# A change to a kernel

A Trainium2 kernel in raw Bass. Each change is traced through the code before it is run; then its result is given, and at the end why.

## The inputs

From the reference program:

~~~python
kernel_name = 'mk_adj_seq_d2_adj_r2_354db5'
~~~

The reference program's inputs, by name, type and shape:

~~~text
x: float32 [16, 512, 128]
adj: int32 [16, 512, 512]
L0_gnn_W1: float32 [128, 128]
L0_gnn_a1: float32 [256, 1]
L0_gnn_W2: float32 [128, 128]
L0_gnn_a2: float32 [256, 1]
L0_gnn_w_ff1: float32 [128, 512]
L0_gnn_b_ff1: float32 [512]
L0_gnn_w_ff2: float32 [512, 128]
L0_gnn_b_ff2: float32 [128]
L0_gnn_g_ln1: float32 [128]
L0_gnn_b_ln1: float32 [128]
L0_gnn_g_ln2: float32 [128]
L0_gnn_b_ln2: float32 [128]
L1_gnn_Wq: float32 [128, 128]
L1_gnn_bq: float32 [128]
L1_gnn_Wk: float32 [128, 128]
L1_gnn_bk: float32 [128]
L1_gnn_Wv: float32 [4, 128, 128]
L1_gnn_bv: float32 [4, 128]
L1_gnn_Wo: float32 [128, 128]
L1_gnn_bo: float32 [128]
L1_gnn_W1: float32 [128, 512]
L1_gnn_b1: float32 [512]
L1_gnn_W2: float32 [512, 128]
L1_gnn_b2: float32 [128]
L1_gnn_g1: float32 [128]
L1_gnn_beta1: float32 [128]
L1_gnn_g2: float32 [128]
L1_gnn_beta2: float32 [128]
~~~

## The kernel

This version passes the check below. Parts that the changes do not touch are left out, as marked.

~~~python
from contextlib import ExitStack
import concourse.bass as bass
from concourse import mybir
F32 = mybir.dt.float32
BF16 = mybir.dt.bfloat16
I32 = mybir.dt.int32
I8 = mybir.dt.int8
ALU = mybir.AluOpType
ACT = mybir.ActivationFunctionType
AX = mybir.AxisListType
P = 128
HEADS = 8
LN_EPS = 1e-5
# ... lines 14 to 19 left out
    def __init__(self, x, ff, rel):
        self.B, self.N, self.D = x.shape
        self.C = self.N // P
        self.F = ff
        self.FC = ff // P
        self.R = rel
        self.DH = self.D // HEADS
        assert self.D == P and self.N == 512 and self.F == 512 and self.DH == 16
def settle(eng, w):
    eng.sem_inc(w["settled"], 1)
COLUMNS = ["L0_gnn_g_ln1", "L0_gnn_b_ln1", "L0_gnn_b_ff2", "L0_gnn_g_ln2", "L0_gnn_b_ln2", "L1_gnn_bo",
           "L1_gnn_g1", "L1_gnn_beta1", "L1_gnn_b2"]
class Preparation:
    def __init__(self, nc, z, w, io, keep, sb, banks, lent):
        def sem(name):
            return keep.enter_context(nc.semaphore("prep_" + name))
        D, R = z.D, z.R
        self.nc, self.z, self.w, self.banks = nc, z, w, banks
# ... lines 38 to 42 left out
        self.rows = sb("rows", [3, NB])
# ... lines 44 to 46 left out
        self.turned, self.copied, self.mult, self.wcat_ready = sem("turned"), sem("copied"), sem("mult"), sem("wcat_ready")
# ... lines 48 to 50 left out
        raw1, raw2, a1_in, a2_in, rows = self.raw1, self.raw2, self.a1_in, self.a2_in, self.rows
# ... lines 52 to 74 left out
        for dst, src in self.late_loads:
            sp.dma_start(dst, src).then_inc(self.late_loaded, 16)
    def gpsimd(self, pool):
        ident, ident_b = self.w["ident"], self.w["ident_b"]
# ... lines 79 to 87 left out
        D, banks = self.z.D, self.banks
        for dst, src in self.loads:
# ... lines 90 to 109 left out
        D, banks, ident = self.z.D, self.banks, self.w["ident"]
# ... lines 111 to 122 left out
        D, R, w = self.z.D, self.z.R, self.w
        rows, rest, part, part2, acc = self.rows, self.rest, self.part, self.part2, self.acc
        count = [0]
        def then(ins):
            count[0] += 1
            ins.then_inc(self.chain, 1)
            dve.wait_ge(self.chain, count[0])
# ... lines 130 to 141 left out
        then(dve.scalar_tensor_tensor(out=acc[:, :], in0=part[:, :], scalar=e[0:3, 1:2], in1=acc[:, :],
                                      op0=ALU.mult, op1=ALU.add))
        then(dve.scalar_tensor_tensor(out=acc[:, :], in0=part2[:, :], scalar=e[0:3, 2:3], in1=acc[:, :],
                                      op0=ALU.mult, op1=ALU.add))
# ... lines 146 to 150 left out
        self.z, self.w, self.xs, self.codes, self.scratch, self.sem = z, w, xs, codes, scratch, sem
        H, N, C, D, R6 = HEADS, z.N, z.C, z.D, 6 * z.DH
        at = [0]
        def take(words, parts=P):
            at[0] += words
            return shared[0:parts, at[0] - words:at[0]]
        self.q_stack0 = take(H * N // 2, R6 + 2).bitcast(BF16).rearrange("p (h n) -> p h n", h=H)
        self.k_stack0 = take(H * N // 2, R6 + 2).bitcast(BF16).rearrange("p (h n) -> p h n", h=H)
        self.x_own, self.y_t = take(N), take(N)
# ... lines 160 to 192 left out
        DH = self.z.DH
# ... lines 194 to 198 left out
        sp.dma_start(self.x_own[:, :], self.xs[:, 0, :, :].rearrange("p c d -> p (c d)")).then_inc(self.sem("x_own"), 16)
# ... lines 200 to 211 left out
        D, w = self.z.D, self.w
# ... lines 213 to 220 left out
        D, DH = self.z.D, self.z.DH
# ... lines 222 to 232 left out
        R6, g, s, hh = 6 * self.z.DH, n // 16, n // 4, n % 4
# ... lines 234 to 237 left out
            pe.wait_ge(self.sem("peak_read"), n - len(banks) + 1)
# ... lines 239 to 241 left out
        g, s, hh = n // 16, n // 4, n % 4
        dve.wait_ge(self.sem("peak_ready"), n + 1)
        dve.tensor_reduce(self.top[g][:, hh, s % 4:s % 4 + 1], banks[n % len(banks)], AX.X, ALU.max,
                          negate=True).then_inc(self.sem("peak_read"), 1)
    def turn_top(self, pe, bank):
        pe.wait_ge(self.sem("peak_read"), 16)
        pe.transpose(bank[0:16, 0:P], self.top[0][:, :, :].rearrange("p h c -> p (h c)"),
                     self.w["ident"][:, :]).then_inc(self.sem("top0_done"), 1)
# ... lines 250 to 262 left out
    rows = stack[6 * 16:6 * 16 + 2, :, :].rearrange("r h n -> r (h n)")
    return eng.dma_start(rows.rearrange("r (a q) -> r a q", q=P), w["ones"][0:2, :].unsqueeze(1).to_broadcast([2, HEADS * 4, P]))
BLOCKS = 6
# ... lines 266 to 268 left out
    count, _, _, N = blocks.shape
# ... lines 270 to 272 left out
def graph_layer(nc, z, w, io, xs, codes, other, general, flagged, shared, first_qk, sem_b, keep):
    with ExitStack() as ctx:
        def sb(name, shape, dt=F32):
            return ctx.enter_context(nc.sbuf_tensor("a_" + name, shape, dt))
        def ps(name, shape, dt=F32):
            return ctx.enter_context(nc.psum_tensor("a_" + name, shape, dt))
        def sem(name):
            return keep.enter_context(nc.semaphore("a_" + name))
        B, N, D, C, FC = z.B, z.N, z.D, z.C, z.FC
# ... lines 282 to 284 left out
        x_t = sb("x_t", [P, N])
# ... lines 286 to 296 left out
        inv = [sb(f"inv{k}", [P, C]) for k in range(2)]
        y = [sb(f"y{k}", [P, C, D]) for k in range(2)]
        stats = [sb(f"stats{k}", [P, C, 6]) for k in range(2)]
        mv = [sb(f"mv{k}", [P, C, 2]) for k in range(2)]
        lnv = [sb(f"lnv{k}", [P, C]) for k in range(2)]
        rstd = [sb(f"rstd{k}", [P, C]) for k in range(2)]
        shift = sb("shift", [P, C])
        h_t = sb("h_t", [P, N])
        y1_t = sb("y1_t", [P, N])
        hid = sb("hid", [P, FC, N])
        pair = ps("pair", [P, 2, 512])
        turn = ps("turn", [P, 512])
        row = [ps(f"row{k}", [P, 512]) for k in range(2)]
        out = ps("out", [P, 512])
        mid = [ps(f"mid{k}", [P, 512]) for k in range(2)]
# ... lines 312 to 320 left out
        x_turned, x_t_ready = sem("x_turned"), sem("x_t_ready")
# ... lines 322 to 332 left out
        summed = [sem(f"summed{k}") for k in range(2)]
        stats_ready = [sem(f"stats_ready{k}") for k in range(2)]
        mv_ready = [sem(f"mv_ready{k}") for k in range(2)]
        ln_done = [sem(f"ln_done{k}") for k in range(2)]
        rstd_ready = [sem(f"rstd_ready{k}") for k in range(2)]
        shift_ready = sem("shift_ready")
        centred = [sem(f"centred{k}") for k in range(2)]
# ... lines 340 to 342 left out
        mid_done, hid_ready = sem("mid_done"), sem("hid_ready")
# ... lines 344 to 347 left out
        ctx.enter_context(nc.allow_non_contiguous_dma(reason="a few hundred values, once"))
        block = ctx.enter_context(nc.Block())
        def steps(eng, step):
            for t in range(4):
                if t == 2:
                    eng.wait_ge(prep.late_loaded, 16 * len(prep.late_loads))
                step(t, True, t >= 1, t >= 2, t >= 3, True)
            with eng.Fori(4, B - 1) as t:
                step(t, True, True, True, True, True)
            step(B - 1, True, True, True, True, False)
# ... lines 358 to 366 left out
        def _(sp):
            def load(t):
                sp.wait_ge(x_turned, t)
                settle(sp, w)
                sp.dma_start(x_in[:, :, :], io["x"][t, :, :].rearrange("(p c) d -> p c d", c=C)).then_inc(x_loaded, 16)
                sp.wait_ge(code_ready, C * t)
                settle(sp, w)
                sp.dma_start(adj_in[:, :, :], io["adj"][t, :, :].rearrange("(p c) j -> p c j", c=C)).then_inc(adj_loaded, 16)
                sp.dma_start(xs[:, t, :, :], io["x"][t, :, :].rearrange("(p c) d -> p c d", c=C)).then_inc(xs_loaded, 16)
            load(0)
            load(1)
            prep.sync(sp)
            with sp.Fori(2, B) as t:
                load(t)
            sp.wait_ge(x_kept, 1)
            sp.wait_ge(scaled[0], B - 1)
            first_qk.move(sp)
# ... lines 384 to 386 left out
            def turn_x(b):
                pe.wait_ge(x_loaded, 16 * b + 16)
                if not (isinstance(b, int) and b < 3):
                    pe.wait_ge(summed[0], b - 2)
                for c in range(C):
                    mm = pe.transpose(turn[:, c * P:(c + 1) * P], x_in[:, c, :], ident[:, :])
                mm.then_inc(x_turned, 1)
# ... lines 394 to 537 left out
                pe.wait_ge(sem_b("x_own"), 16)
# ... lines 539 to 670 left out
            def keep_x(b):
                act.wait_ge(n_turned, b + 1)
                act.wait_ge(summed[0], b + 1)
                act.activation(xs[:, b, :, :].rearrange("p c d -> p (c d)"), mid[1][:, :], ACT.Identity,
                               bias=w["col"]["L0_gnn_b_ln2"], scale=w["col"]["L0_gnn_g_ln2"]).then_inc(x_kept, 1)
# ... lines 676 to 679 left out
            def centre(b):
                act.wait_ge(shift_ready, b + 1)
                act.wait_ge(n_turned, b)
                for c in range(C):
                    act.activation(y[1][:, c, :], mid[0][:, c * P:(c + 1) * P], ACT.Identity, bias=shift[:, c:c + 1],
                                   scale=rstd[1][:, c:c + 1]).then_inc(centred[1], 1)
            def hidden(b, f):
                act.wait_ge(mid_done, FC * b + f + 1)
                act.wait_ge(ff_done, b)
                act.activation(hid[:, f, :], mid[f % 2][:, :], ACT.Relu, bias=w["bff1"][0][:, f:f + 1]).then_inc(hid_ready, 1)
# ... lines 690 to 865 left out
                dve.scalar_tensor_tensor(out=y1_t[:, :], in0=out[:, :], scalar=w["col"]["L0_gnn_b_ff2"], in1=h_t[:, :],
                                         op0=ALU.add, op1=ALU.add).then_inc(summed[1], 1)
# ... lines 868 to 877 left out
        def _(pool):
            def step(t, begin, first, second, feed, more):
                if begin and isinstance(t, int) and t == 0:
                    encode(pool, 0, range(C))
                if second:
                    scale_hw(t - 2)
                if more:
                    if first:
                        pool.wait_ge(scaled[0], t)
                    encode(pool, t + 1, range(C))
                if isinstance(t, int) and t == 3:
                    first_qk.pads(pool)
            def scale_hw(b):
                pool.wait_ge(inv_ready[1], b + 1)
                pool.wait_ge(round2_done, b)
                settle(pool, w)
                pool.tensor_tensor(hw_n[:, :, :], hw[:, :, 0:D], inv[1][:, :].unsqueeze(2).to_broadcast([P, C, D]),
                                   ALU.mult).then_inc(scaled[1], 1)
            prep.gpsimd(pool)
            steps(pool, step)
            for b in range(2):
# ... lines 899 to 905 stand in the diff
        def ps(name, shape, dt=F32):
            return ctx.enter_context(nc.psum_tensor("b_" + name, shape, dt))
        B, N, D, C, H, DH, R = z.B, z.N, z.D, z.C, HEADS, z.DH, z.R
        G, GH = 2, HEADS // 2
        S = G * C
        T = 3 * DH
# ... lines 912 to 917 stand in the diff
        parts, rest = first_qk.parts, first_qk.rest
        val = [first_qk.val0, sb("val1", [P, C, H, 32])]
# ... lines 920 to 926 left out
        o_t = [sb(f"o_t{k}", [P, N]) for k in range(G)]
        inv = [sb(f"inv{k}", [P, C, GH]) for k in range(G)]
        o = first_qk.o
        y = sb("y", [P, C, D])
        o_all_t = y[:, :, :].rearrange("p c d -> p (c d)")
        stats = sb("stats", [P, C, 6])
        mv = sb("mv", [P, C, 2])
        lnv = sb("lnv", [P, C])
        rstd = sb("rstd", [P, C])
        shift = sb("shift", [P, C])
        score = [ps(f"score{k}", [P, 2, N]) for k in range(2)]
# ... lines 938 to 943 stand in the diff
                (3, "late", "turn_o", -1), (4, "early", "v0", 1), (4, "late", "out", -1), (5, "late", "y", -1),
                (6, "early", "v1", 1), (6, "late", "top0", 1), (7, "late", "o0", 0)],
# ... lines 946 to 953 left out
        def reads_before(path, b, name):
            pos = [at[2] for at in ITEMS[path]].index(name)
            def count(turn, end):
                return sum(0 <= t + by < end for t in range(turn + 1)
                           for n, (_, _, _, by) in enumerate(ITEMS[path]) if t < turn or n < pos)
            if isinstance(b, int):
# ... lines 960 to 978 stand in the diff
            eng.wait_ge(flagged, 1)
            flag = eng.value_load(general[0:1, 0:1], min_val=0, max_val=1)
            with eng.If(flag):
# ... lines 982 to 985 left out
        def _(sp):
            def run(path, rels):
# ... lines 988 to 996 left out
                    sp.dma_start(x_own[:, :], xs[:, b, :, :].rearrange("p c d -> p (c d)")).then_inc(sem("x_own"), 16)
# ... lines 998 to 1003 left out
                def turn(b, par):
# ... lines 1005 to 1010 left out
                turns(sp, turn)
                for n in range(2):
# ... lines 1013 to 1018 stand in the diff
            def run(path, rels):
                NR = len(rels)
                def peaks(b, par, s, hh):
# ... lines 1022 to 1028 left out
                    past(pe, sem("peak_read"), (S * b + s) * GH + hh - 1)
# ... lines 1030 to 1045 left out
                def weigh(t, par, s, rel):
# ... lines 1047 to 1050 left out
                    if rel is None:
                        pe.wait_ge(sem("exp_ready"), 2 * (S * b + s) + 2)
                        if isinstance(b, int) and b < 2 and s == 0:
                            pe.wait_ge(sem("pads0"), 2)
                            pe.wait_ge(consts, b if path == 0 else 1)
                        if s == 0 and not (path == 0 and isinstance(b, int) and b == 0):
                            pe.wait_ge(sem("misc_read"), reads_before(path, *((b - 1, "v1") if path == 0 else (b, "v3"))) + 1)
                        if c == 0:
                            past(pe, sem("o_t_ready"), G * b + g)
# ... lines 1060 to 1067 stand in the diff
                                       start=(c == 0 and rel is None), stop=(c == C - 1 and rel == NR - 1))
                    mm.then_inc(sem("weighed" if rel is None else "picked_used"), 1)
                def item(t, name, by):
# ... lines 1071 to 1073 left out
                    past(pe, sem("misc_read"), reads_before(path, t, name))
# ... lines 1075 to 1078 left out
                        pe.wait_ge(sem("x_own"), 16 * (b + 1))
# ... lines 1080 to 1088 left out
                        pe.wait_ge(sem("peak_read"), (S * b + (g + 1) * C) * GH)
# ... lines 1090 to 1092 left out
                        pe.wait_ge(sem("o_t_ready"), G * b + g + 1)
# ... lines 1094 to 1104 left out
                def turn(b, par):
                    for s in range(S):
# ... lines 1107 to 1119 left out
                        peaks(b, par, s, 3)
                        for name, by in items(path, s, "late"):
                            item(b, name, by)
# ... lines 1123 to 1130 stand in the diff
                NR = len(rels)
                def exps(b, s, u):
# ... lines 1133 to 1140 stand in the diff
                                   scale=float(DH) ** -0.5).then_inc(sem("exp_ready"), 1)
                def keep_o(b, par, s):
                    b, par, s = moved(b, par, s, -2)
                    if not live(b) or s % C != C - 1:
                        return
                    g = s // C
                    act.wait_ge(sem("picked_used"), NR * (S * b + s + 1))
                    act.wait_ge(sem(f"o{g}_done"), b)
                    act.copy(o_t[g][:, :], o_ps[:, :]).then_inc(sem("o_t_ready"), 1)
# ... lines 1150 to 1167 left out
                        last.then_inc(sem("misc_read"), 1)
# ... lines 1169 to 1175 left out
                        act.mul(dval[R - 1][:, c, :, 0:DH], src[:, 0, :, :], -1.0).then_inc(sem("misc_read"), 1)
                    elif name == "turn_o":
                        act.wait_ge(sem("centred"), C * b)
                        act.copy(o_all_t[:, :], misc[:, :]).then_inc(sem("misc_read"), 1)
                    elif name == "y":
                        act.copy(y[:, :, :], misc[:, :].rearrange("p (c d) -> p c d", c=C)).then_inc(sem("misc_read"), 1)
# ... lines 1182 to 1186 left out
                    act.wait_ge(sem("misc_read"), reads_before(path, t, name) + 1)
# ... lines 1188 to 1198 left out
                        act.wait_ge(sem("misc_read"), reads_before(path, t, "qk"[n]) + 1)
# ... lines 1200 to 1202 left out
                        act.wait_ge(sem("mv_ready"), C * b + C)
                        act.activation(lnv[:, :], mv[:, :, 1], ACT.Ln, bias=w["eps"][:, :]).then_inc(sem("ln_done"), 1)
                        act.wait_ge(sem("ln_done"), b + 1)
                        act.wait_ge(sem("centred"), C * b)
                        act.activation(rstd[:, :], lnv[:, :], ACT.Exp, scale=-0.5).then_inc(sem("rstd_ready"), 1)
                def centre(b, chunks):
                    if live(b):
                        act.wait_ge(sem("shift_ready"), b + 1)
                        for c in chunks:
                            act.activation(xs[:, b, c, :], y[:, c, :], ACT.Identity, bias=shift[:, c:c + 1],
                                           scale=rstd[:, c:c + 1]).then_inc(sem("centred"), 1)
                def turn(b, par):
                    for s in range(S):
# ... lines 1216 to 1229 left out
                        if s not in (3, 5):
                            for name, by in items(path, s, "late"):
                                item(b, par, name, by)
                                load_tops(b, par, name, by)
# ... lines 1234 to 1242 stand in the diff
                NR = len(rels)
                def peaks(b, par, s, hh):
                    b, par, s = moved(b, par, s, LEAD)
# ... lines 1246 to 1248 left out
                    dve.wait_ge(sem("peak_ready"), (S * b + s) * GH + hh + 1)
                    if c == 0 and hh == 0:
                        dve.wait_ge(sem(f"top{g}_done"), b)
                    dve.tensor_reduce(top[g][:, hh, c:c + 1], peak[hh % 2][:, :], AX.X, ALU.max,
                                      negate=True).then_inc(sem("peak_read"), 1)
                def pick(b, par, s):
                    b, par, s = moved(b, par, s, -1)
                    if not live(b):
                        return
                    dve.wait_ge(sem("exp_ready"), 2 * (S * b + s) + 2)
                    for rel in range(NR):
# ... lines 1260 to 1273 stand in the diff
                        else:
                            dve.tensor_scalar(mask[rel][:, :, :], codes[:, b, :, :], 0.0, None, ALU.is_lt)\
                               .then_inc(sem("mask_low"), 1)
                            dve.wait_ge(sem("mask_low"), b + 1)
                            dve.scalar_tensor_tensor(out=mask[rel][:, :, :].rearrange("p c n -> p (c n)"),
                                                     in0=codes[:, b, :, :].rearrange("p c n -> p (c n)"), scalar=float(R - 1),
                                                     in1=mask[rel][:, :, :].rearrange("p c n -> p (c n)"),
                                                     op0=ALU.is_gt, op1=ALU.add).then_inc(sem("mask_ready"), 1)
# ... lines 1282 to 1293 left out
                                          ALU.subtract).then_inc(sem("misc_read"), 1)
# ... lines 1295 to 1301 left out
                           .then_inc(sem("misc_read"), 1)
# ... lines 1303 to 1307 left out
                        dve.wait_ge(sem("turn_o_done"), b)
# ... lines 1309 to 1333 left out
                def turn(b, par):
                    for s in range(S):
# ... lines 1336 to 1352 left out
                                masks(b, par)
                        if s == 5:
# ... lines 1355 to 1362 stand in the diff
            pool.memset(val[1][:, :, :, DH:DH + 1], 1.0)
            for k in range(1, R):
                last = pool.memset(dval[k][:, :, :, DH:32], 0.0)
            last.then_inc(consts, 1)
            def run(path, rels):
                NR = len(rels)
                def pick(b, par, s):
                    if not live(b):
                        return
                    past(pool, sem("mask_ready"), 2 * b if path == 0 else b + 1)
                    for rel in range(NR):
# ... lines 1374 to 1380 stand in the diff
                def third_part(b, n):
                    if live(b):
                        pool.wait_ge(sem(f"part1_ready{n}"), b + 1)
                        pool.tensor_tensor(parts[n][:, 2, :], rest[n][:, :], parts[n][:, 1, :],
                                           ALU.subtract).then_inc(sem(f"part2_ready{n}"), 1)
                def turn(b, par):
                    for s in range(S):
                        pick(b, par, s)
                        if s in (1, 4):
# ... lines 1390 to 1547 stand in the diff
                            "g1", "beta1", "g2", "beta2")]
def build(nc, io, out):
    z = Sizes(io["x"], io["L0_gnn_w_ff1"].shape[1], io["L1_gnn_Wv"].shape[0])
    with ExitStack() as keep:
        def sb(name, shape, dt=F32, till=keep):
            return till.enter_context(nc.sbuf_tensor(name, shape, dt))
        xs = sb("xs", [P, z.B, z.C, z.D])
        codes = sb("codes", [P, z.B, z.C, z.N], I8)
        other = sb("other", [P, 1])
        general = sb("general", [1, 1], I32)
        flagged = keep.enter_context(nc.semaphore("flagged"))
        w = {
            "settled": keep.enter_context(nc.semaphore("settled")),
# ... lines 1561 to 1571 left out
        shared = sb("shared", [P, z.B * z.C * (z.D + 4)])
        scratch = nc.dram_tensor("scratch", [2, 2, BLOCKS, z.DH, HEADS, z.N], BF16, kind="Internal").ap()
        made = {}
        def sem(name):
            if name not in made:
                made[name] = keep.enter_context(nc.semaphore("b_" + name))
            return made[name]
        first_qk = FirstQueries(z, w, xs, codes, scratch, shared, sem, sb)
        w["wff1"], w["wff2"] = [None, sb("wff1_1", [P, z.F])], [None, sb("wff2_1", [P, z.FC, z.D])]
        with ExitStack() as first:
            w["wcat"] = sb("wcat", [P, z.D + 4], till=first)
# ... lines 1583 to 1590 stand in the diff
    from concourse.bass_utils import run_bass_kernel_spmd
    nc = bacc.Bacc("TRN2", target_bir_lowering=False, num_devices=1)
    arrays, io = {}, {}
    for name in INPUTS:
        a = np.ascontiguousarray(inputs[name])
        arrays["in_" + name] = a
        io[name] = nc.dram_tensor("in_" + name, a.shape, mybir.dt.from_np(a.dtype), kind="ExternalInput").ap()
# ... lines 1598 to 1601 left out
~~~

## The check

Each version is built for the chip and then run in the instruction-level simulator with its race detector on. The run must end, and the outputs must be finite and agree with the reference within bounds. A version can fail by a data race, a semaphore race, a deadlock, NaN or inf, wrong values, a read of memory that it has not written, or a refusal by the build. The simulator fills memory that was never written with NaN and refuses most reads of bytes that still belong to an earlier tile. The race detector takes semaphore waits and drains, with what follows from them, as order. Queue order serves between TensorE's matmuls and transposes, except in the row-tile case below; on another engine it does not order a compute instruction's write after an earlier compute instruction's read, whatever the distance. It also counts as data races, when nothing orders them, two engines on one PSUM bank and 32-partition quadrant, reads included; two matmuls from different row tiles of one tiling mode into one bank and quadrant; and two Pool instructions in which different Q7 cores both read or both write the same 16 partitions, the cores being counted from each operand's start partition. A wait on an engine's compute instruction covers its earlier compute instructions. Most reads of SBUF or PSUM bytes last written under another tensor's name are refused, padding included.

## Change 1, to the kernel above

~~~diff
--- before.py
+++ after.py
@@ -899,7 +899,7 @@
                 scale_hw(B - 2 + b)
                 for n in range(2):
                     first_qk.third_part(pool, b, n)
-def attention(nc, block, z, w, xs, codes, general, flagged, scratch, first_qk, sem, keep):
+def attention(nc, block, z, w, xs, codes, general, flagged, scratch, first_qk, sem, shared, out, keep):
     with ExitStack() as ctx:
         def sb(name, shape, dt=F32):
             return ctx.enter_context(nc.sbuf_tensor("b_" + name, shape, dt))
@@ -912,6 +912,7 @@
         K = 6 * DH
         LEAD = 6
         POOL_HEADS = 3
+        FREE = 1
         q_stack = [first_qk.q_stack0, sb("q_stack1", [K + 2, H, N], BF16)]
         k_stack = [first_qk.k_stack0, sb("k_stack1", [K + 2, H, N], BF16)]
         x_own, y_t = first_qk.x_own, first_qk.y_t
@@ -938,6 +939,9 @@
         peak = [ps(f"peak{k}", [P, N]) for k in range(2)]
         o_ps = ps("o_ps", [P, N])
         misc = ps("misc", [P, 512])
+        ff = FeedForward(z, w, xs, out, shared,
+                         (score[0][:, 0, :], [score[0][:, 1, :], score[1][:, 0, :], score[1][:, 1, :], peak[0][:, :]],
+                          peak[1][:, :], o_ps[:, :]), sem("centred"), sb, lambda name: keep.enter_context(nc.semaphore("c_" + name)))
         consts = keep.enter_context(nc.semaphore("b_consts"))
         ITEMS = {
             0: [(0, "late", "q", 2), (1, "late", "o1", -1), (2, "late", "top1", 0), (3, "early", "k", 2),
@@ -960,19 +964,26 @@
                 return count(b, B)
             first, each = count(2, 99), count(3, 99) - count(2, 99)
             return b * each + (first - 2 * each)
-        def turns(eng, turn):
+        def turns(eng, turn, last=lambda: None):
             for b in range(2):
                 turn(b, b)
             with eng.Fori(1, B // 2 - 1) as half:
                 for k in range(2):
                     turn(2 * half + k, k)
-            for b in range(B - 2, B + 1):
+            for b in range(B - 2, B):
                 turn(b, b % 2)
+            last()
         def past(eng, sem, value):
             if not isinstance(value, int) or value > 0:
                 eng.wait_ge(sem, value)
         def moved(b, par, s, by):
             return b + (s + by) // S, (par + (s + by) // S) % 2, (s + by) % S
+        def pool_heads(b, s):
+            return POOL_HEADS - (isinstance(b, int) and b == B - 1 and s >= FREE)
+        def pool_picks(steps):
+            return POOL_HEADS * steps - (max(0, steps - S * (B - 1) - FREE) if isinstance(steps, int) else 0)
+        def vector_picks(steps):
+            return (GH - POOL_HEADS) * steps + (max(0, steps - S * (B - 1) - FREE) if isinstance(steps, int) else 0)
         def at_most(value, bound):
             return min(value, bound) if isinstance(value, int) else value
         def both_paths(eng, run):
@@ -1013,6 +1024,7 @@
                     sp.wait_ge(sem(f"parts_out{n}"), 48 * B)
             load_ones(sp, w, k_stack[1]).then_inc(sem("ones_in1"), 16)
             both_paths(sp, run)
+            ff.store_all(sp)
         @block.tensor
         def _(pe):
             ident, ident_b = w["ident"], w["ident_b"]
@@ -1060,8 +1072,9 @@
                         src, v = prob[s % 2], val[par]
                     else:
                         n = NR * (S * b + s) + rel
-                        pe.wait_ge(sem("picked_pool"), POOL_HEADS * (n + 1))
-                        pe.wait_ge(sem("picked_dve"), (GH - POOL_HEADS) * (n + 1))
+                        by_pool = pool_heads(b, s)
+                        pe.wait_ge(sem("picked_pool"), NR * pool_picks(S * b + s) + by_pool * (rel + 1))
+                        pe.wait_ge(sem("picked_dve"), NR * vector_picks(S * b + s) + (GH - by_pool) * (rel + 1))
                         src, v = picked[(NR * s + rel) % 2], dval[par if path == 0 else rel]
                     for hh in range(GH):
                         mm = pe.matmul(o_ps[32 * hh:32 * hh + 32, :], v[:, c, GH * g + hh, :], src[:, hh, :],
@@ -1123,8 +1136,44 @@
                 def weigh_picked(b, par, s):
                     for rel in range(NR):
                         weigh(b, par, s, rel)
-                turns(pe, turn)
+                def last():
+                    weigh_picked(B, 0, 0)
+                    weigh(B, 0, 0, None)
+                    pe.wait_ge(sem("peak_read"), S * B * GH)
+                    ff.turn_x(pe, 0)
+                    ff.up(pe, 0, 0)
+                    weigh_picked(B, 0, 1)
+                    pe.wait_ge(sem("misc_read"), reads_before(path, B, "o1"))
+                turns(pe, turn, last)
             both_paths(pe, run)
+            ff.turn_x(pe, 1)
+            ff.second(pe, 0)
+            pe.wait_ge(sem("o_t_ready"), G * B)
+            for c in range(C):
+                mm = pe.transpose(misc[:, c * P:(c + 1) * P], o_t[1][:, c * P:(c + 1) * P], ident[:, :])
+            mm.then_inc(sem("o1_done"), 1)
+            ff.up(pe, 1, 1)
+            pe.wait_ge(sem("last_read"), 1)
+            for c in range(C):
+                mm = pe.transpose(misc[:, c * P:(c + 1) * P], o[:, c, :], ident[:, :])
+            mm.then_inc(sem("turn_o_done"), 1)
+            ff.turn_back(pe, 0)
+            ff.turn_x(pe, 2)
+            ff.second(pe, 1)
+            pe.wait_ge(sem("last_read"), 2)
+            pe.matmul(misc[:, :], w["wo"][:, :], o_all_t[:, :], start=True, stop=True).then_inc(sem("out_done"), 1)
+            ff.up(pe, 2, 0)
+            pe.wait_ge(sem("last_read"), 3)
+            for c in range(C):
+                mm = pe.transpose(misc[:, c * P:(c + 1) * P], y_t[:, c * P:(c + 1) * P], ident[:, :])
+            mm.then_inc(sem("y_done"), 1)
+            ff.turn_back(pe, 1)
+            ff.tensor_step(pe, 3, 1)
+            with pe.Fori(2, B // 2) as half:
+                for k in range(2):
+                    ff.tensor_step(pe, 2 * half + k, k)
+            ff.second(pe, B - 1)
+            ff.turn_back(pe, B - 1)
         @block.scalar
         def _(act):
             def run(path, rels):
@@ -1133,8 +1182,8 @@
                     if not live(b):
                         return
                     if u == 0:
-                        past(act, sem("picked_pool"), POOL_HEADS * NR * (S * b + s - 1))
-                        past(act, sem("picked_dve"), (GH - POOL_HEADS) * NR * (S * b + s - 1))
+                        past(act, sem("picked_pool"), NR * pool_picks(S * b + s - 1))
+                        past(act, sem("picked_dve"), NR * vector_picks(S * b + s - 1))
                         past(act, sem("weighed"), S * b + s - 1)
                     act.wait_ge(sem(f"score_ready{u}"), S * b + s + 1)
                     act.activation(prob[s % 2][:, 2 * u:2 * u + 2, :], score[u][:, :, :], ACT.Exp,
@@ -1234,9 +1283,36 @@
                         if s == 0:
                             centre(b - 2, (2, 3))
                         if s == 7:
-                            centre(b - 1, range(C) if isinstance(b, int) and b == B else (0, 1))
-                turns(act, turn)
+                            centre(b - 1, (0, 1))
+                def last():
+                    keep_o(B, 0, 0)
+                    centre(B - 2, (2, 3))
+                    ff.keep_x(act, 0, 0)
+                    ff.hidden(act, 0)
+                    keep_o(B, 0, 1)
+                turns(act, turn, last)
             both_paths(act, run)
+            for n in range(2):
+                act.wait_ge(sem(f"parts_out{n}"), 48 * B)
+            ff.keep_x(act, 1, 1)
+            ff.hidden(act, 1)
+            act.wait_ge(sem("centred"), C * (B - 1))
+            act.wait_ge(sem("turn_o_done"), B)
+            act.copy(o_all_t[:, :], misc[:, :]).then_inc(sem("last_read"), 1)
+            ff.keep_x(act, 2, 0)
+            ff.hidden(act, 2)
+            act.wait_ge(sem("y_done"), B)
+            act.copy(y[:, :, :], misc[:, :].rearrange("p (c d) -> p c d", c=C)).then_inc(sem("last_read"), 1)
+            ff.keep_x(act, 3, 1)
+            ff.hidden(act, 3)
+            act.wait_ge(sem("shift_ready"), B)
+            for c in range(C):
+                act.activation(xs[:, B - 1, c, :], y[:, c, :], ACT.Identity, bias=shift[:, c:c + 1],
+                               scale=rstd[:, c:c + 1]).then_inc(sem("centred"), 1)
+            with act.Fori(2, B // 2) as half:
+                for k in range(2):
+                    ff.keep_x(act, 2 * half + k, k)
+                    ff.hidden(act, 2 * half + k)
         @block.vector
         def _(dve):
             def run(path, rels):
@@ -1260,14 +1336,14 @@
                         n = NR * (S * b + s) + rel
                         past(dve, sem("picked_used"), n - 1)
                         m = mask[par if path == 0 else rel][:, s % C, :]
-                        for hh in range(POOL_HEADS, GH):
+                        for hh in range(pool_heads(b, s), GH):
                             dve.tensor_tensor(picked[(NR * s + rel) % 2][:, hh, :], prob[s % 2][:, hh, :], m,
                                               ALU.mult).then_inc(sem("picked_dve"), 1)
                 def masks(b, par):
                     if not live(b):
                         return
-                    past(dve, sem("picked_pool"), POOL_HEADS * NR * S * b)
-                    past(dve, sem("picked_dve"), (GH - POOL_HEADS) * NR * S * b)
+                    past(dve, sem("picked_pool"), NR * pool_picks(S * b))
+                    past(dve, sem("picked_dve"), NR * vector_picks(S * b))
                     for rel, code in enumerate(rels):
                         if code is not None:
                             dve.tensor_scalar(mask[rel][:, :, :], codes[:, b, :, :], code, None, ALU.is_equal)
@@ -1355,8 +1431,57 @@
                             norm_stats(b)
                         if s == 6:
                             shifts(b - 1)
-                turns(dve, turn)
+                def last():
+                    ff.take(dve, 0)
+                    pick(B, 0, 0)
+                turns(dve, turn, last)
             both_paths(dve, run)
+            ff.take(dve, 1)
+            ff.take(dve, 2)
+            ff.add(dve, 0, 0)
+            src = misc[:, :].rearrange("p (c h k) -> p c h k", c=C, h=GH)
+            dve.wait_ge(sem("turn_o_done"), B - 1)
+            dve.wait_ge(sem("o1_done"), B)
+            dve.reciprocal(inv[1][:, :, :], src[:, :, :, DH]).then_inc(sem("inv_ready1"), 1)
+            dve.wait_ge(sem("inv_ready1"), B)
+            dve.tensor_tensor(o[:, :, GH * DH:].rearrange("p c (h d) -> p c h d", h=GH), src[:, :, :, 0:DH],
+                              inv[1][:, :, :].unsqueeze(3).to_broadcast([P, C, GH, DH]), ALU.mult).then_inc(sem("last_read"), 1)
+            ff.norm(dve, 0)
+            ff.take(dve, 3)
+            ff.add(dve, 1, 1)
+            dve.wait_ge(sem("y_done"), B - 1)
+            dve.wait_ge(sem("out_done"), B)
+            dve.scalar_tensor_tensor(out=y_t[:, :], in0=misc[:, :], scalar=w["col"]["L1_gnn_bo"],
+                                     in1=xs[:, B - 1, :, :].rearrange("p c d -> p (c d)"),
+                                     op0=ALU.add, op1=ALU.add).then_inc(sem("last_read"), 1)
+            ff.norm(dve, 1)
+            ff.take(dve, 4)
+            ff.add(dve, 2, 0)
+            dve.wait_ge(sem("shift_ready"), B - 1)
+            dve.wait_ge(sem("last_read"), 4)
+            for c in range(C):
+                dve.bn_stats(stats[:, c, :], y[:, c, :]).then_inc(sem("stats_ready"), 1)
+            dve.wait_ge(sem("stats_ready"), C * B)
+            for c in range(C):
+                dve.bn_aggr(mv[:, c, :], stats[:, c, :]).then_inc(sem("mv_ready"), 1)
+            dve.wait_ge(sem("mv_ready"), C * B)
+            dve.wait_ge(sem("centred"), C * (B - 1))
+            ff.inverse_root(dve, ff.last_root, 0, mv, rstd)
+            dve.scalar_tensor_tensor(out=shift[:, :], in0=mv[:, :, 0], scalar=-1.0, in1=rstd[:, :],
+                                     op0=ALU.mult, op1=ALU.mult).then_inc(sem("shift_ready"), 1)
+            ff.norm(dve, 2)
+            ff.take(dve, 5)
+            ff.add(dve, 3, 1)
+            ff.norm(dve, 3)
+            with dve.Fori(2, B // 2 - 1) as half:
+                for k in range(2):
+                    t = 2 * half + k + 1
+                    ff.take(dve, t + 1)
+                    ff.add(dve, t - 1, k)
+                    ff.norm(dve, t - 1)
+            for b in range(B - 2, B):
+                ff.add(dve, b, b % 2)
+                ff.norm(dve, b)
         @block.gpsimd
         def _(pool):
             pool.memset(val[1][:, :, :, DH + 1:32], 0.0)
@@ -1374,7 +1499,7 @@
                         n = NR * (S * b + s) + rel
                         past(pool, sem("picked_used"), n - 1)
                         m = mask[par if path == 0 else rel][:, s % C, :]
-                        for hh in range(POOL_HEADS):
+                        for hh in range(pool_heads(b, s)):
                             pool.wait_ge(sem("exp_ready"), 2 * (S * b + s) + hh // 2 + 1)
                             pool.tensor_tensor(picked[(NR * s + rel) % 2][:, hh, :], prob[s % 2][:, hh, :], m,
                                                ALU.mult).then_inc(sem("picked_pool"), 1)
@@ -1390,158 +1515,130 @@
                             third_part(b + 2, s // 4)
                 turns(pool, turn)
             both_paths(pool, run)
-        return sem("centred")
-def feed_forward(nc, block, z, w, xs, attended, out, keep):
-    with ExitStack() as ctx:
-        def sb(name, shape, dt=F32):
-            return ctx.enter_context(nc.sbuf_tensor("c_" + name, shape, dt))
-        def ps(name, shape, dt=F32):
-            return ctx.enter_context(nc.psum_tensor("c_" + name, shape, dt))
-        def sem(name):
-            return keep.enter_context(nc.semaphore("c_" + name))
-        ROUNDS = 3
-        ROOT_GUESS = float(0x5F3759DF)
-        B, N, D, C, FC = z.B, z.N, z.D, z.C, z.FC
-        x_own = sb("x_own", [P, C, D])
-        x_t = [sb(f"x_t{k}", [P, N]) for k in range(2)]
-        hid = sb("hid", [P, FC, N])
-        y_t = sb("y_t", [P, N])
-        y = sb("y", [P, C, D])
-        res = sb("res", [P, C, D])
-        stats = sb("stats", [P, C, 6])
-        mv = sb("mv", [P, C, 2])
-        var = sb("var", [P, C])
-        square = sb("square", [P, C])
-        rstd = sb("rstd", [P, C])
-        turn = ps("turn", [P, 512])
-        mid = [ps(f"mid{k}", [P, 512]) for k in range(FC)]
-        down = ps("down", [P, 512])
-        back = ps("back", [P, 512])
-        own, turned, x_t_ready = sem("own"), sem("turned"), sem("x_t_ready")
-        mid_done = [sem(f"mid_done{f}") for f in range(FC)]
-        hid_ready = [sem(f"hid_ready{f}") for f in range(FC)]
-        down_done, summed, backed = sem("down_done"), sem("summed"), sem("backed")
-        stats_ready, mv_ready = sem("stats_ready"), sem("mv_ready")
-        root_step, centred, normed, stored = sem("root_step"), sem("centred"), sem("normed"), sem("stored")
-        def steps(eng, step):
-            step(0, 0, True, False)
-            step(1, 1, True, True)
-            with eng.Fori(1, B // 2) as half:
-                for k in range(2):
-                    step(2 * half + k, k, True, True)
-            step(B, 0, False, True)
-        @block.sync
-        def _(sp):
-            def store(b):
-                sp.wait_ge(normed, b + 1)
-                settle(sp, w)
-                sp.dma_start(out[b, :, :].rearrange("(p c) d -> p c d", c=C), res[:, :, :]).then_inc(stored, 16)
-            store(0)
-            with sp.Fori(1, B) as b:
-                store(b)
-            sp.wait_ge(stored, 16 * B)
-        @block.tensor
-        def _(pe):
-            def step(t, par, first, second):
-                if first:
-                    pe.wait_ge(own, t + 1)
-                    pe.wait_ge(x_t_ready, t)
-                    for c in range(C):
-                        mm = pe.transpose(turn[:, c * P:(c + 1) * P], x_own[:, c, :], w["ident"][:, :])
-                    mm.then_inc(turned, 1)
-                if second:
-                    pe.wait_ge(summed, t - 1)
-                    for f in range(FC):
-                        pe.wait_ge(hid_ready[f], t)
-                        mm = pe.matmul(down[:, :], w["wff2"][1][:, f, :], hid[:, f, :], start=(f == 0), stop=(f == FC - 1))
-                    mm.then_inc(down_done, 1)
-                if first:
-                    pe.wait_ge(x_t_ready, t + 1)
-                    for f in range(FC):
-                        pe.wait_ge(hid_ready[f], t)
-                        pe.matmul(mid[f][:, :], w["wff1"][1][:, f * P:(f + 1) * P], x_t[par][:, :],
-                                  start=True, stop=True).then_inc(mid_done[f], 1)
-                if second:
-                    pe.wait_ge(summed, t)
-                    pe.wait_ge(centred, C * (t - 1))
-                    for c in range(C):
-                        mm = pe.transpose(back[:, c * P:(c + 1) * P], y_t[:, c * P:(c + 1) * P], w["ident"][:, :])
-                    mm.then_inc(backed, 1)
-            steps(pe, step)
-        @block.scalar
-        def _(act):
-            def step(t, par, first, second):
-                if first:
-                    act.wait_ge(turned, t + 1)
-                    act.wait_ge(mid_done[FC - 1], t)
-                    if not (isinstance(t, int) and t == 0):
-                        act.wait_ge(summed, t - 1)
-                    act.activation(x_t[par][:, :], turn[:, :], ACT.Identity, bias=w["col"]["L1_gnn_beta1"],
-                                   scale=w["col"]["L1_gnn_g1"]).then_inc(x_t_ready, 1)
-                    for f in range(FC):
-                        act.wait_ge(mid_done[f], t + 1)
-                        act.activation(hid[:, f, :], mid[f][:, :], ACT.Gelu, bias=w["bff1"][1][:, f:f + 1]).then_inc(hid_ready[f], 1)
-            steps(act, step)
-        @block.vector
-        def _(dve):
-            def inverse_root(b):
-                each = 2 + 3 * ROUNDS
-                n = [0]
-                def then(ins):
-                    n[0] += 1
-                    ins.then_inc(root_step, 1)
-                    dve.wait_ge(root_step, each * b + n[0])
-                then(dve.tensor_scalar(var[:, :], mv[:, :, 1], LN_EPS, None, ALU.add))
-                then(dve.tensor_scalar(rstd[:, :].bitcast(I32), var[:, :].bitcast(I32), -0.5, ROOT_GUESS, ALU.mult, ALU.add))
-                for _ in range(ROUNDS):
-                    then(dve.tensor_tensor(square[:, :], rstd[:, :], rstd[:, :], ALU.mult))
-                    then(dve.scalar_tensor_tensor(out=square[:, :], in0=square[:, :], scalar=-0.5, in1=var[:, :],
-                                                  op0=ALU.mult, op1=ALU.mult))
-                    then(dve.scalar_tensor_tensor(out=rstd[:, :], in0=square[:, :], scalar=1.5, in1=rstd[:, :],
-                                                  op0=ALU.add, op1=ALU.mult))
-            def take(t):
-                dve.wait_ge(attended, C * t + C)
-                dve.wait_ge(turned, t)
-                dve.tensor_copy(x_own[:, :, :], xs[:, t, :, :]).then_inc(own, 1)
-            def step(t, par, first, second):
-                if second:
-                    b = t - 1
-                    dve.wait_ge(down_done, t)
-                    dve.wait_ge(x_t_ready, t)
-                    dve.wait_ge(backed, b)
-                    dve.scalar_tensor_tensor(out=y_t[:, :], in0=down[:, :], scalar=w["col"]["L1_gnn_b2"], in1=x_t[1 - par][:, :],
-                                             op0=ALU.add, op1=ALU.add).then_inc(summed, 1)
-                    dve.wait_ge(backed, t)
-                    for c in range(C):
-                        dve.bn_stats(stats[:, c, :], back[:, c * P:(c + 1) * P]).then_inc(stats_ready, 1)
-                    dve.wait_ge(stats_ready, C * t)
-                    settle(dve, w)
-                    for c in range(C):
-                        dve.bn_aggr(mv[:, c, :], stats[:, c, :]).then_inc(mv_ready, 1)
-                    dve.wait_ge(mv_ready, C * t)
-                    for c in range(C):
-                        dve.scalar_tensor_tensor(out=y[:, c, :], in0=back[:, c * P:(c + 1) * P], scalar=mv[:, c, 0:1], in1=w["ln"][:, 0, :],
-                                                 op0=ALU.subtract, op1=ALU.mult).then_inc(centred, 1)
-                    inverse_root(b)
-                    dve.wait_ge(centred, C * t)
-                    dve.wait_ge(stored, 16 * b)
-                    for c in range(C):
-                        last = dve.scalar_tensor_tensor(out=res[:, c, :], in0=y[:, c, :], scalar=rstd[:, c:c + 1],
-                                                        in1=w["ln"][:, 1, :], op0=ALU.mult, op1=ALU.add)
-                    last.then_inc(normed, 1)
-            take(0)
-            take(1)
-            take(2)
-            step(1, 1, True, True)
-            with dve.Fori(1, B // 2 - 1) as half:
-                for k in range(2):
-                    t = 2 * half + k
-                    take(t + 1)
-                    step(t, k, True, True)
-            take(B - 1)
-            step(B - 2, 0, True, True)
-            step(B - 1, 1, True, True)
-            step(B, 0, False, True)
+class FeedForward:
+    ROUNDS = 3
+    ROOT_GUESS = float(0x5F3759DF)
+    def __init__(self, z, w, xs, out, shared, banks, attended, sb, sem):
+        self.z, self.w, self.xs, self.out, self.attended = z, w, xs, out, attended
+        N, C, D, FC = z.N, z.C, z.D, z.FC
+        at = [0]
+        def take(words):
+            at[0] += words
+            return shared[:, at[0] - words:at[0]]
+        def rows(flat):
+            return flat.rearrange("p (c d) -> p c d", c=C)
+        self.hid = take(FC * N).rearrange("p (f n) -> p f n", f=FC)
+        self.y_t, self.y, self.res, x_t0 = take(N), rows(take(C * D)), rows(take(C * D)), take(N)
+        self.x_own = rows(take(C * D))
+        take(N)
+        self.x_t = [x_t0, take(N)]
+        self.stats, self.mv = sb("c_stats", [P, C, 6]), sb("c_mv", [P, C, 2])
+        self.var, self.square, self.rstd = sb("c_var", [P, C]), sb("c_square", [P, C]), sb("c_rstd", [P, C])
+        self.turn, self.mid, self.down, self.back = banks
+        self.own, self.turned, self.x_t_ready = sem("own"), sem("turned"), sem("x_t_ready")
+        self.mid_done = [sem(f"mid_done{f}") for f in range(FC)]
+        self.hid_ready = [sem(f"hid_ready{f}") for f in range(FC)]
+        self.down_done, self.summed, self.backed = sem("down_done"), sem("summed"), sem("backed")
+        self.stats_ready, self.mv_ready = sem("stats_ready"), sem("mv_ready")
+        self.root_step, self.last_root = sem("root_step"), sem("last_root")
+        self.centred, self.normed, self.stored = sem("centred"), sem("normed"), sem("stored")
+    def store(self, sp, b):
+        sp.wait_ge(self.normed, b + 1)
+        settle(sp, self.w)
+        sp.dma_start(self.out[b, :, :].rearrange("(p c) d -> p c d", c=self.z.C), self.res[:, :, :]).then_inc(self.stored, 16)
+    def store_all(self, sp):
+        self.store(sp, 0)
+        with sp.Fori(1, self.z.B) as b:
+            self.store(sp, b)
+        sp.wait_ge(self.stored, 16 * self.z.B)
+    def turn_x(self, pe, t):
+        pe.wait_ge(self.x_t_ready, t)
+        pe.wait_ge(self.own, t + 1)
+        for c in range(self.z.C):
+            mm = pe.transpose(self.turn[:, c * P:(c + 1) * P], self.x_own[:, c, :], self.w["ident"][:, :])
+        mm.then_inc(self.turned, 1)
+    def up(self, pe, t, par):
+        pe.wait_ge(self.x_t_ready, t + 1)
+        for f in range(self.z.FC):
+            pe.wait_ge(self.hid_ready[f], t)
+            pe.matmul(self.mid[f], self.w["wff1"][1][:, f * P:(f + 1) * P], self.x_t[par][:, :],
+                      start=True, stop=True).then_inc(self.mid_done[f], 1)
+    def second(self, pe, b):
+        FC = self.z.FC
+        pe.wait_ge(self.summed, b)
+        for f in range(FC):
+            pe.wait_ge(self.hid_ready[f], b + 1)
+            mm = pe.matmul(self.down, self.w["wff2"][1][:, f, :], self.hid[:, f, :], start=(f == 0), stop=(f == FC - 1))
+        mm.then_inc(self.down_done, 1)
+    def turn_back(self, pe, b):
+        C = self.z.C
+        pe.wait_ge(self.centred, C * b)
+        pe.wait_ge(self.summed, b + 1)
+        for c in range(C):
+            mm = pe.transpose(self.back[:, c * P:(c + 1) * P], self.y_t[:, c * P:(c + 1) * P], self.w["ident"][:, :])
+        mm.then_inc(self.backed, 1)
+    def tensor_step(self, pe, t, par):
+        self.turn_x(pe, t)
+        self.second(pe, t - 1)
+        self.up(pe, t, par)
+        self.turn_back(pe, t - 1)
+    def keep_x(self, act, t, par):
+        act.wait_ge(self.mid_done[self.z.FC - 1], t)
+        if not (isinstance(t, int) and t == 0):
+            act.wait_ge(self.summed, t - 1)
+        act.wait_ge(self.turned, t + 1)
+        act.activation(self.x_t[par][:, :], self.turn, ACT.Identity, bias=self.w["col"]["L1_gnn_beta1"],
+                       scale=self.w["col"]["L1_gnn_g1"]).then_inc(self.x_t_ready, 1)
+    def hidden(self, act, t):
+        for f in range(self.z.FC):
+            act.wait_ge(self.mid_done[f], t + 1)
+            act.activation(self.hid[:, f, :], self.mid[f], ACT.Gelu, bias=self.w["bff1"][1][:, f:f + 1]).then_inc(self.hid_ready[f], 1)
+    def take(self, dve, t):
+        dve.wait_ge(self.turned, t)
+        dve.wait_ge(self.attended, self.z.C * (t + 1))
+        dve.tensor_copy(self.x_own[:, :, :], self.xs[:, t, :, :]).then_inc(self.own, 1)
+    def add(self, dve, b, par):
+        dve.wait_ge(self.x_t_ready, b + 1)
+        dve.wait_ge(self.backed, b)
+        dve.wait_ge(self.down_done, b + 1)
+        dve.scalar_tensor_tensor(out=self.y_t[:, :], in0=self.down, scalar=self.w["col"]["L1_gnn_b2"], in1=self.x_t[par][:, :],
+                                 op0=ALU.add, op1=ALU.add).then_inc(self.summed, 1)
+    def inverse_root(self, dve, done, b, mv, rstd):
+        each = 2 + 3 * self.ROUNDS
+        var, square = self.var, self.square
+        n = [0]
+        def then(ins):
+            n[0] += 1
+            ins.then_inc(done, 1)
+            dve.wait_ge(done, each * b + n[0])
+        then(dve.tensor_scalar(var[:, :], mv[:, :, 1], LN_EPS, None, ALU.add))
+        then(dve.tensor_scalar(rstd[:, :].bitcast(I32), var[:, :].bitcast(I32), -0.5, self.ROOT_GUESS, ALU.mult, ALU.add))
+        for _ in range(self.ROUNDS):
+            then(dve.tensor_tensor(square[:, :], rstd[:, :], rstd[:, :], ALU.mult))
+            then(dve.scalar_tensor_tensor(out=square[:, :], in0=square[:, :], scalar=-0.5, in1=var[:, :],
+                                          op0=ALU.mult, op1=ALU.mult))
+            then(dve.scalar_tensor_tensor(out=rstd[:, :], in0=square[:, :], scalar=1.5, in1=rstd[:, :],
+                                          op0=ALU.add, op1=ALU.mult))
+    def norm(self, dve, b):
+        C, w = self.z.C, self.w
+        dve.wait_ge(self.backed, b + 1)
+        for c in range(C):
+            dve.bn_stats(self.stats[:, c, :], self.back[:, c * P:(c + 1) * P]).then_inc(self.stats_ready, 1)
+        dve.wait_ge(self.stats_ready, C * (b + 1))
+        settle(dve, w)
+        for c in range(C):
+            dve.bn_aggr(self.mv[:, c, :], self.stats[:, c, :]).then_inc(self.mv_ready, 1)
+        dve.wait_ge(self.mv_ready, C * (b + 1))
+        for c in range(C):
+            dve.scalar_tensor_tensor(out=self.y[:, c, :], in0=self.back[:, c * P:(c + 1) * P], scalar=self.mv[:, c, 0:1],
+                                     in1=w["ln"][:, 0, :], op0=ALU.subtract, op1=ALU.mult).then_inc(self.centred, 1)
+        self.inverse_root(dve, self.root_step, b, self.mv, self.rstd)
+        dve.wait_ge(self.centred, C * (b + 1))
+        dve.wait_ge(self.stored, 16 * b)
+        for c in range(C):
+            last = dve.scalar_tensor_tensor(out=self.res[:, c, :], in0=self.y[:, c, :], scalar=self.rstd[:, c:c + 1],
+                                            in1=w["ln"][:, 1, :], op0=ALU.mult, op1=ALU.add)
+        last.then_inc(self.normed, 1)
 INPUTS = ["x", "adj"] + ["L0_gnn_" + n for n in (
     "W1", "a1", "W2", "a2", "w_ff1", "b_ff1", "w_ff2", "b_ff2", "g_ln1", "b_ln1", "g_ln2", "b_ln2")] + [
     "L1_gnn_" + n for n in ("Wq", "bq", "Wk", "bk", "Wv", "bv", "Wo", "bo", "W1", "b1", "W2", "b2",
@@ -1583,8 +1680,7 @@
             w["wff1"][0], w["wff2"][0] = sb("wff1_0", [P, z.F], till=first), sb("wff2_0", [P, z.FC, z.D], till=first)
             graph_layer(nc, z, w, io, xs, codes, other, general, flagged, shared, first_qk, sem, keep)
         with nc.Block() as block:
-            normed = attention(nc, block, z, w, xs, codes, general, flagged, scratch, first_qk, sem, keep)
-            feed_forward(nc, block, z, w, xs, normed, out, keep)
+            attention(nc, block, z, w, xs, codes, general, flagged, scratch, first_qk, sem, shared, out, keep)
 def kernel(**inputs):
     import numpy as np
     from concourse import bacc
~~~

### Trace

1. Hunks in order.
- `attention` gains `shared, out`; `FREE = 1`; `ff = FeedForward(...)` is built on the attention PSUM banks and on `shared`.
- `turns` stops at B-1 and calls `last()`. `pool_heads`, `pool_picks` and `vector_picks` are new.
- SP: `ff.store_all` after the paths.
- PE, ACT, DVE: pick counts change. The old turn B becomes `last()` plus an explicit tail interleaved with feed-forward steps, with new `last_read` and `last_root`.
- Pool: picks `pool_heads(b, s)` heads.
- `feed_forward` becomes the class; `build` drops its call.

2. Pick counts. For b = B-1, s = 0, Pool takes 3 heads; for s = 1..7 it takes 2. `pool_picks(8(B-1)+2)` is 3*steps - 1, and the real tail is 3+2: equal. `vector_picks` adds the same amount: 1+2 = 3. In `weigh`, `NR * pool_picks(S*b+s) + by_pool*(rel+1)` follows the producers' rel-by-rel order. Do all engines agree on when b is an integer? The Fori reaches B-3 at most; turns B-2 and B-1 are Python ints, and `moved` keeps them so. `masks(B-1)` gives max(0,-1) = 0. The counts agree.

3. Head 2 of `picked` changes writer from Pool to DVE. DVE first waits for `picked_used` n-1, so PE has consumed step n-2, which had itself waited for Pool. `prob` reuse is guarded in `exps` by both corrected counts. Closed.

4. What did turn B hold? PE: picked SB-2, plain SB-1, picked SB-1, and items with by = -1: o1, turn_o, out, y. `last()` issues the weighs in that order; the tail issues the four items. Pool's `pick` is not shifted, so turn B-1 ends it. ACT's `keep_o(B,0,1)` moves to B-1, s = 7. `centre(B-2,(2,3))` is in `last()`, making `centred` C(B-1). DVE's `pick(B,0,0)` is step SB-1. Path 1's item table is left out, so its list cannot be compared.

5. PSUM handover. Feed-forward uses `score[0][:,0]` as turn, the three other score halves and `peak[0]` as mid, `peak[1]` as down and `o_ps` as back. Could ACT still be reading score? `weigh(B,0,0,None)` waits for `exp_ready` 2*(8(B-1)+7)+2 = 16B, the last Exp. Then `peak_read` S*B*GH frees both peak banks. `o_ps` is still accumulating when `turn_x(0)` runs, but on another bank; `turn_back(0)` comes after `o_t_ready` G*B. Misc is freed by `reads_before(path, B, "o1")`. Each handover has its wait.

6. SBUF handover. FirstQueries puts `q_stack0` at words 0-2047, `k_stack0` at 2048-4095, `x_own` at 4096-4607, `y_t` at 4608-5119. FeedForward puts `hid` at 0-2047; `y_t`, `y`, `res`, `x_t0` at 2048-4095; `x_own` at 4096-4607; it skips 512, so attention's `y_t` survives; `x_t1` is at 5120-5631. Batch B-1 is odd and uses `q_stack[1]`, so the stack bytes were last read for B-2, before the PE instruction behind `turned`. `keep_x(0)` and `hidden(0)` wait on PE work issued later.

7. What lies at 5120? The takes are left out. ACT waits for `parts_out{n}` 48*B for both n before `keep_x(act, 1, 1)`, which would cover parts and, behind them, rest. The printed lines do not show a different owner. All views are of `shared`, so no foreign tensor name arises.

8. `take(0)` writes `x_own` while attention finishes. PE's reads for batch B-1 belong to its preparation; DVE has since passed `peak_ready` and `exp_ready` waits from later PE work. The final residual reads `xs[:, B-1]`, not `x_own`. Closed on the printed items of path 0.

9. Deadlock, `last()`: DVE take(0) gives own 1; PE turns; ACT `keep_x(0)` needs turned 1, mid_done 0; PE up(0) gets x_t_ready 1; ACT hidden(0); PE weighs the last pick, from DVE `pick` and Pool; ACT `keep_o`. No cycle.

10. Tail, first part. PE turn_x(1) needs own 2 (DVE take(1), turned 1). second(0) needs hid_ready 1. DVE take(2) needs turned 2, then add(0) needs down_done 1. PE o1 needs o_t_ready; DVE normalises o: last_read 1. up(1) needs x_t_ready 2; ACT supplies it before waiting for `turn_o_done` B. PE turns o after last_read 1; ACT copies: 2. turn_back(0), turn_x(2) (own 3), second(1) (hid_ready 2), out after 2; up(2) needs x_t_ready 3, which ACT gives after its copy. DVE norm(0), take(3), add(1) (down_done 2), residual: 3. PE y transposes; ACT copies: 4. Every wait has a producer ahead of it.

11. Is `last_read` a semaphore race, with DVE and ACT both incrementing? Each increment waits for a PE step that waited for the one before: DVE, PE, ACT, PE, DVE, PE, ACT. Ordered.

12. Tail, second part. tensor_step(3): own 4, hid_ready 3, x_t_ready 4 from `keep_x(3)` (summed 2, turned 4). turn_back(2) needs centred 8 from norm(1) and summed 3 from add(2). DVE's final stats need last_read 4; shift_ready becomes B; ACT writes `xs[B-1]` and `centred` reaches CB. DVE norm(2) needs backed 3; take(5) needs turned 5 from the PE loop at t = 4, whose own 5 exists from take(4). add(3), norm(3) follow.

13. Loop ends. DVE half = 2, k = 0: take(6), add(4,0), norm(4). The last trip, half = B//2-2, k = 1: take(B-1), add(B-3,1), norm(B-3); then B-2 and B-1. PE runs to t = B-1, then second and turn_back for B-1. ACT covers 4..B-1. Parities match. take(B-1) needs `attended` CB, which ACT raised before its loop.

14. Same-engine reuse on DVE. Next `rstd` is written after `stats_ready`, a wait on a later DVE instruction, which covers the earlier `res` read; `res` waits for `stored` 16b. `y` is written after `mv_ready`. Attention's `rstd` and `shift` are rewritten after `centred` C(B-1), which covers ACT's reads; `last_root` starts at 0 with b = 0. ACT's copy into `y` (as `o_all_t`) follows that same `centred`. Second copy follows `y_done`, later than PE's out matmul.

15. Operands. PSUM has 4+2+1+1 = 8 banks and none is added; new SBUF tensors total 176 bytes per partition before padding, while the large ones moved into `shared`. Each DVE op has at most one PSUM tensor input, as the Trainium skill's PSUM page requires; Pool touches no PSUM and SP stores from SBUF. Names `inv_ready1`, `out_done`, `y_done` must match left-out increments; `y_done` and `out_done` follow the visible pattern of `turn_o_done`.

16. Forecast: no fault on the printed lines. The riskiest new access is ACT's write of `x_t[1]` over first-query memory, closed by the `parts_out` waits; next, PE's first write into the score banks, closed by `exp_ready` 16B. The remaining doubt lies in left-out layouts and path 1's items. A pass is expected.

Verdict before the run: it passes the check (chance of passing: 82 in 100).

### Result

The version passed the check. It also gave the right result on a Trainium2 chip.

## Why change 1 passed

A near version failed with a data race:

~~~text
RaceCondition: Single-core race (core 0)
WRITE(shared) without proper synchronization with prior op READ(shared) which is PE instruction #4094, but this WRITE is only synchronized with PE instructions through #4093.
Prior Instruction I-7894 :  PE Matmult wait:S[c_own]>=R[PE_tmp_7891] out=[dt.float32@b_score0_set:[[1024, 128], [1, 128]]] in=[dt.float32@ident_set:[[128, 128], [1, 128]], dt.float32@shared_set+4096:[[8448, 128], [1, 128]]] start_tensor_calc=True stop_tensor_calc=True is_transpose=True tile_size=(128, 128) tile_position=(0, 0) 
[cut]
~~~

From that version to this one:

~~~diff
--- before.py
+++ after.py
@@ -1480,5 +1480,4 @@
                     ff.add(dve, t - 1, k)
                     ff.norm(dve, t - 1)
-            ff.take(dve, B - 1)
             for b in range(B - 2, B):
                 ff.add(dve, b, b % 2)
~~~

The place that could most easily break is the one `x_own` buffer in `shared`, which DVE rewrites for every batch. `take` opens with `dve.wait_ge(self.turned, t)`, so batch t is copied in only after PE's transposes of batch t-1. That wait suffices only if each t is taken once. Here `take` runs for 0 to 5 before the DVE loop, and the loop's `ff.take(dve, t + 1)` covers 6 to B-1; 8448 words in `shared` give B = 16, so 16 takes.

The near version adds `ff.take(dve, B - 1)` after the loop, a second take of the same batch. The first one raised `own` to B, which released `turn_x(B - 1)`. The repeat waits for `turned` B-1, which covers only `turn_x(B - 2)`.

The message names a PE transpose waiting on `c_own` and reading `shared_set+4096`, which is `x_own`'s first word: 2048 for `hid` plus four blocks of 512. The write is likely the repeated copy. #4093 is likely the last transpose of `turn_back(B - 3)`, which `norm(B - 3)` awaited through `backed`.

The deciding rule, from the check and the message, is that a write needs a semaphore path from another engine's earlier read; the repeat had none.

The trace in hindsight. Step 13 decided it most closely: it recounts the last trip as `take(B-1)`, so no further take is needed after the loop. It did not say that a repeat would race. Step 8 tests only the first write of `x_own`, and steps 10 and 12 name the `turned` waits as progress conditions, not as protection of PE's reads. Step 16 ranked `x_t[1]` over first-query memory as riskiest instead.



Step 7 rested on left-out takes, steps 4 and 8 on partly printed item lists, and step 15 on unseen increments of `y_done` and `out_done`. The pass settles these doubts for the simulator, on the paths that its inputs take; path 1 may not have run.

To carry over. When takes into a single buffer are split between unrolled calls and a loop, list the index of every call including the last trip: a wait on the previous reader protects one write per index, not a repeat.
